# Attention phase: bias tiles produced in pairs every second step with a longer lead, an eight-slot bias scratch, and separate semaphores for Q and K loads

A Trainium2 kernel in raw Bass, reviewed for correctness before it was run.

## The reference

~~~python
import numpy as np
import jax
import jax.numpy as jnp
def _softmax(x, axis=-1):
    return jax.nn.softmax(x, axis=axis)
def _gelu(x):
    return jax.nn.gelu(x, approximate=True)
def _silu(x):
    return jax.nn.silu(x)
def _sigmoid(x):
    return jax.nn.sigmoid(x)
def _layernorm(x, axis=-1, eps=1e-05):
    m = jnp.mean(x, axis=axis, keepdims=True)
    v = jnp.var(x, axis=axis, keepdims=True)
    return (x - m) / jnp.sqrt(v + eps)
def _scatter_add(tgt, idx, src, axis=0):
    return tgt.at[idx].add(src)
def _segment_sum(src, seg, n):
    return jax.ops.segment_sum(src, seg, n)
kernel_name = 'mk_seq_postln_d1_jaxref_r4_cf2db9'
def setup_inputs(seed: int=0):
    np.random.seed(seed)
    _w = jnp.asarray
    def _L0_attn_setup():
        import jax, jax.numpy as jnp
        import numpy as np
        B, L, D, H = (4, 256, 256, 16)
        HD = D // H
        MAX_LEN = 256
        SCALE = HD ** 0.5
        def _rel_idx(seq_len):
            r = jnp.arange(seq_len)
            dist = r[None, :] - r[:, None]
            return jnp.clip(dist, -MAX_LEN, MAX_LEN) + MAX_LEN
        key = jax.random.key(seed)
        ks = jax.random.split(key, 7)
        sd = 1.0 / np.sqrt(D)
        x = jax.random.normal(ks[0], (B, L, D), dtype=jnp.float32)
        Wq = jax.random.normal(ks[1], (D, D), dtype=jnp.float32) * sd
        Wk = jax.random.normal(ks[2], (D, D), dtype=jnp.float32) * sd
        Wv = jax.random.normal(ks[3], (D, D), dtype=jnp.float32) * sd
        Wo = jax.random.normal(ks[4], (D, D), dtype=jnp.float32) * sd
        pek = jax.random.normal(ks[5], (2 * MAX_LEN + 1, HD), dtype=jnp.float32) / np.sqrt(HD)
        pev = jax.random.normal(ks[6], (2 * MAX_LEN + 1, HD), dtype=jnp.float32) / np.sqrt(HD)
        return {'x': x, 'Wq': Wq, 'Wk': Wk, 'Wv': Wv, 'Wo': Wo, 'pek': pek, 'pev': pev}
    _L0_attn_in = _L0_attn_setup()
    def _L0_ffn_setup():
        import jax, jax.numpy as jnp
        import numpy as np
        DIM = 256
        HIDDEN = 768
        SCALE = 1.0 / 127.0
        def _dequant(w_int, dtype):
            return w_int.astype(dtype) * jnp.asarray(SCALE, dtype)
        key = jax.random.key(seed)
        k_x, k_g, k_u, k_d = jax.random.split(key, 4)
        x = jax.random.normal(k_x, (4, 512, DIM), dtype=jnp.float32)
        w_gate = jax.random.randint(k_g, (HIDDEN, DIM), -127, 128, dtype=jnp.int32)
        w_up = jax.random.randint(k_u, (HIDDEN, DIM), -127, 128, dtype=jnp.int32)
        w_down = jax.random.randint(k_d, (DIM, HIDDEN), -127, 128, dtype=jnp.int32)
        return {'x': x, 'w_gate': w_gate, 'w_up': w_up, 'w_down': w_down}
    _L0_ffn_in = _L0_ffn_setup()
    _d = {'L0_attn_x': _L0_attn_in['x'], 'L0_attn_Wq': _L0_attn_in['Wq'], 'L0_attn_Wk': _L0_attn_in['Wk'], 'L0_attn_Wv': _L0_attn_in['Wv'], 'L0_attn_Wo': _L0_attn_in['Wo'], 'L0_attn_pek': _L0_attn_in['pek'], 'L0_attn_pev': _L0_attn_in['pev'], 'L0_ffn_w_gate': _L0_ffn_in['w_gate'], 'L0_ffn_w_up': _L0_ffn_in['w_up'], 'L0_ffn_w_down': _L0_ffn_in['w_down']}
    _x0 = _d['L0_attn_x']
    _d['L0_attn_x'] = jax.random.normal(jax.random.fold_in(jax.random.key(seed), 1), (16, 1024, 256), dtype=_x0.dtype)
    del _x0
    return _d
def reference(L0_attn_x, L0_attn_Wq, L0_attn_Wk, L0_attn_Wv, L0_attn_Wo, L0_attn_pek, L0_attn_pev, L0_ffn_w_gate, L0_ffn_w_up, L0_ffn_w_down):
    def _L0_attn_ref(x, Wq, Wk, Wv, Wo, pek, pev):
        import jax, jax.numpy as jnp
        import numpy as np
        B, L, D, H = (4, 256, 256, 16)
        HD = D // H
        MAX_LEN = 256
        SCALE = HD ** 0.5
        def _rel_idx(seq_len):
            r = jnp.arange(seq_len)
            dist = r[None, :] - r[:, None]
            return jnp.clip(dist, -MAX_LEN, MAX_LEN) + MAX_LEN
        b, s, _ = x.shape
        def proj(W):
            return (x @ W.T).reshape(b, s, H, HD).transpose(0, 2, 1, 3)
        Q, K, V = (proj(Wq), proj(Wk), proj(Wv))
        scores = jnp.einsum('bhqd,bhkd->bhqk', Q, K) / SCALE
        idx = _rel_idx(s)
        rel_k = pek[idx]
        scores = scores + jnp.einsum('bhqd,qkd->bhqk', Q, rel_k) / SCALE
        causal = jnp.tril(jnp.ones((s, s), dtype=bool))
        scores = jnp.where(causal[None, None], scores, -jnp.inf)
        attn = jax.nn.softmax(scores, axis=-1)
        out = jnp.einsum('bhqk,bhkd->bhqd', attn, V)
        rel_v = pev[idx]
        out = out + jnp.einsum('bhqk,qkd->bhqd', attn, rel_v)
        out = out.transpose(0, 2, 1, 3).reshape(b, s, D)
        return out @ Wo.T
    def _L0_ffn_ref(x, w_gate, w_up, w_down):
        import jax, jax.numpy as jnp
        import numpy as np
        DIM = 256
        HIDDEN = 768
        SCALE = 1.0 / 127.0
        def _dequant(w_int, dtype):
            return w_int.astype(dtype) * jnp.asarray(SCALE, dtype)
        wg = _dequant(w_gate, x.dtype)
        wu = _dequant(w_up, x.dtype)
        wd = _dequant(w_down, x.dtype)
        gate = jnp.einsum('bsd,hd->bsh', x, wg)
        up = jnp.einsum('bsd,hd->bsh', x, wu)
        h = jax.nn.silu(gate) * up
        return jnp.einsum('bsh,dh->bsd', h, wd)
    x = L0_attn_x
    x = _layernorm(x + _L0_attn_ref(x, L0_attn_Wq, L0_attn_Wk, L0_attn_Wv, L0_attn_Wo, L0_attn_pek, L0_attn_pev), axis=-1)
    x = _layernorm(x + _L0_ffn_ref(x, L0_ffn_w_gate, L0_ffn_w_up, L0_ffn_w_down), axis=-1)
    return x
_drawn_inputs = setup_inputs
def setup_inputs(seed=0):
    import zlib
    import numpy as np
    out = dict(_drawn_inputs(seed))
    spreads = {}
    factors = {}
    for name, (base, spread) in spreads.items():
        noise = np.random.default_rng([zlib.crc32(name.encode()), seed]).standard_normal(out[name].shape)
        drawn = base * np.exp(spread * noise) if base else spread * noise
        out[name] = jnp.asarray(drawn.astype(out[name].dtype))
    for name, factor in factors.items():
        out[name] = (out[name] * factor).astype(out[name].dtype)
    return out
~~~

## The kernel before

This version passed the check below.

Parts that the change does not touch are left out, as marked.

~~~python
from contextlib import ExitStack
import concourse.bass as bass
from concourse import mybir
ALU = mybir.AluOpType
ACT = mybir.ActivationFunctionType
F32 = mybir.dt.float32
BF16 = mybir.dt.bfloat16
I32 = mybir.dt.int32
AX = mybir.AxisListType
P = 128
HD = 16
MAXD = 256
GRP = 4
CHUNK = 512
CT = CHUNK // P
TERMS_Q = (0, 1, 2, 0, 1, 0)
TERMS_K = (2, 1, 0, 1, 0, 0)
RUNS = ((0, 3, 0), (3, 2, 0), (5, 1, 0)), ((0, 3, 0), (3, 2, 1), (5, 1, 2))
ROWS = HD * len(TERMS_Q)
NEG = -1.0e30
BIG = 3.0e38
EPS = 1e-5
W_SCALE = 1.0 / 127.0
BAND = MAXD + P
ROW = GRP * MAXD
WIDE = ROW + P
# ... lines 27 to 36 left out
def project(nc, x, wq, wk, wv, pek, pev, qk_scr, v_scr):
# ... lines 38 to 40 left out
    with ExitStack() as ctx:
        sb = lambda n, s, d=F32: ctx.enter_context(nc.sbuf_tensor(n, s, d))
        ps = lambda n, s: ctx.enter_context(nc.psum_tensor(n, s, F32))
        sem = lambda n: ctx.enter_context(nc.semaphore(n))
# ... lines 45 to 72 left out
        def _(sp):
            for i, w in enumerate((wq, wk, wv)):
                sp.dma_start(w_in[:, i], w.rearrange("(t p) d -> p t d", p=P)).then_inc(w_loaded, 16)
            for g in range(2):
                by_row = bass.AP(pek.tensor, pek.offset, [[1, HD], [0, GRP], [1, 1]])
                sp.dma_start(pe0[g * P // 2:(g + 1) * P // 2, :], by_row).then_inc(w_loaded, 16)
            sp.dma_start(pv0[:, :], pev[0:1, :].to_broadcast([P, HD])).then_inc(w_loaded, 16)
            def load(r, j):
                sp.dma_start(x_in[:, j], x[r, j * CHUNK:(j + 1) * CHUNK, :]
# ... lines 82 to 167 left out
        def _(act):
            for n in range(6):
                act.wait_ge(w_tr, n + 1)
                dst, src = w_t[:, n // 2, n % 2], tr_ps[:, n % 2, 0:dim]
                if n < 4:
                    dst = dst.rearrange("p (g d h) -> p g h d", d=HD, h=GRP)
                    src = src.rearrange("p (g h d) -> p g h d", d=HD, h=GRP)
                act.activation(dst, src, ACT.Copy).then_inc(w_ready, 1)
            def take_x(r, j):
                for c in range(2):
# ... lines 178 to 180 left out
            def body(r, first, last):
                for j in range(2):
# ... lines 183 to 187 left out
                    for m in range(4):
# ... lines 189 to 192 left out
                        if m < 2:
                            act.activation(full[:, m % 2], pr_ps[:, m % 2], ACT.Copy, scale=float(HD) ** -0.5) \
                                .then_inc(full_ready, 1)
                        else:
                            act.activation(full[:, m % 2], pr_ps[:, m % 2], ACT.Identity, bias=pe0[:, 0:1]) \
                                .then_inc(full_ready, 1)
                        if m:
# ... lines 200 to 207 left out
        def _(dve):
            dve.wait_ge(w_loaded, 16 * 6)
            dve.wait_ge(v_pad, 1)
            def body(r, first, last):
                for j in range(2):
# ... lines 213 to 222 left out
                            .then_inc(rest_ready, 1)
                    for h in range(2):
                        dve.wait_ge(v_mm, 2 * (2 * r + j) + h + 1)
                        if j or not first:
                            dve.wait_ge(v_saved[h], 16 * 4 * (2 * r + j))
                        dve.tensor_tensor(
                            v_out[:, h, :, :, 0:HD].rearrange("p t h c -> p (t h) c"),
                            v_ps[:, h].rearrange("p t (h c) -> p (t h) c", c=HD),
                            pv0[:, :].unsqueeze(1).to_broadcast([P, 2 * dim // HD, HD]), ALU.add).then_inc(v_ready, 1)
            peeled(dve, n_iter, body)
def attention(nc, qk_scr, v_scr, pek, pev, attn):
    n_iter, groups, width, seq = attn.shape
    QB = seq // P
    TILES = 2 * QB
    RING = 3
    LEAD = 4
    DEPTH = 5
    SET = 5
    VW = 2 * HD
    assert QB == 8 and groups == 2 and width == GRP * VW and BAND == 3 * P
    B_OLD, B_RAW, B_OWN, B_STEP = 0, ROW - P, 2 * ROW, ROW
    BIAS_W = B_OWN + GRP * MAXD
    X_OLD, X_RAW, X_OWN, X_STEP = 0, WIDE, ROW + WIDE + BAND, WIDE + P
    PROB_W = X_OWN + GRP * MAXD
    with ExitStack() as ctx:
        sb = lambda n, s, d=F32: ctx.enter_context(nc.sbuf_tensor(n, s, d))
        ps = lambda n, s: ctx.enter_context(nc.psum_tensor(n, s, F32))
        sem = lambda n: ctx.enter_context(nc.semaphore(n))
        sem2 = lambda n: [sem(f"{n}{i}") for i in range(2)]
        bias_scr = nc.dram_tensor("bias_scr", (4, P + P * WIDE), F32).ap()
        prob_scr = nc.dram_tensor("prob_scr", (4, P * WIDE), F32).ap()
        ident = sb("a_ident", [P, P])
        pk_in = sb("a_pk_in", [HD, MAXD + 1])
        pk_diff = sb("a_pk_diff", [HD, MAXD])
        pk_rest = sb("a_pk_rest", [HD, MAXD])
        pk_parts = sb("a_pk_parts", [HD, 3, MAXD], BF16)
        pk = sb("a_pk", [P, MAXD], BF16)
        pv_in = sb("a_pv_in", [P, 2, HD])
        pv_0 = sb("a_pv_0", [P, HD])
        pv = sb("a_pv", [P, 2, VW])
        q_s = sb("a_q", [P, 2, GRP, seq], BF16)
        k_s = sb("a_k", [P, 2, GRP, seq], BF16)
        v_s = sb("a_v", [P, 2, QB, GRP, VW])
        b_out = sb("a_b_out", [P, 2, GRP, MAXD])
        bias = sb("a_bias", [P, 3, BIAS_W])
        neg_s = sb("a_neg_s", [P, 2, BAND])
        far_neg = sb("a_far_neg", [P, GRP])
        neg_max = sb("a_neg_max", [P, GRP])
        far = [sb(f"a_far{i}", [P, GRP, n * P]) for i, n in enumerate((QB - 3, 1))]
        prob = sb("a_prob", [P, 3, PROB_W])
        wide0 = sb("a_wide0", [P, P + GRP * P])
        older = sb("a_older", [P, GRP + 1, P])
        none = sb("a_none", [P, GRP + 1, P])
        p_t = [sb(f"a_p_t{i}", [P, GRP, n * P]) for i, n in enumerate((QB, QB // 2))]
        band = sb("a_band", [P, 2, GRP, MAXD])
        band_t = sb("a_band_t", [P, 2, GRP, MAXD])
        o_t = sb("a_o_t", [P, 2, P])
        s_ps = ps("a_s_ps", [P, 2, seq])
        t_ps = ps("a_t_ps", [P, RING, 512])
        o_ps = ps("a_o_ps", [P, 512])
        id_zero, id_ready, set_ready = sem("a_id_zero"), sem("a_id_ready"), sem("a_set_ready")
        pe_loaded, pk_step, pk_placed, pv_ready = sem("a_pe_loaded"), sem("a_pk_step"), sem("a_pk_placed"), sem("a_pv_ready")
        pad_saved = sem("a_pad_saved")
        pool_turn, dve_turn = sem("a_pool_turn"), sem("a_dve_turn")
        qk_loaded, v_loaded = sem2("a_qk_loaded"), sem2("a_v_loaded")
        b_mm, b_evac = sem("a_b_mm"), sem("a_b_evac")
        b_saved, b_loaded = sem2("a_b_saved"), [sem(f"a_b_loaded{i}") for i in range(3)]
        qk_mm, far_max, max_ready, exp_ready = sem("a_qk_mm"), sem("a_far_max"), sem("a_max_ready"), sem("a_exp_ready")
        old_masked, own_masked = sem("a_old_masked"), sem("a_own_masked")
        older_ready, wide_ready = sem("a_older_ready"), sem("a_wide_ready")
        p_saved, p_loaded = [sem(f"a_p_saved{i}") for i in range(4)], sem2("a_p_loaded")
        t_mm, r_mm = sem("a_t_mm"), sem("a_r_mm")
        t_evac = {"act": sem("a_t_evac_act"), "dve": sem("a_t_evac_dve")}
        r_evac = sem2("a_r_evac")
        pv_mm, o_mm, o_evac = sem("a_pv_mm"), sem("a_o_mm"), sem("a_o_evac")
        stored = sem2("a_stored")
        block = ctx.enter_context(nc.Block())
        BIAS_SLOTS = (0, 2)
        P_LAG = 6
        BAND_SLOTS = ((1, 3), (2, 3))
        VALUE_SLOTS = ((0, 3), (1, 3), (2, 3))
        REL_SLOT = (3, 3)
        LOADS = ((0, 0), (1, 0)), ((0, 1), (0, 2)), ((1, 1), (1, 2))
        ORDER = (7, 3, 6, 2, 5, 1, 4, 0)
        def q_block(k):
            return ORDER[k % QB]
        def near(qb):
            return min(qb + 1, 3)
        def spread(first, step, n):
            return bass.AP(first.tensor, first.offset, [first.ap[0], [step, n], first.ap[-1]])
        def slots(tile, at, n):
            return spread(tile[:, at:at + P], MAXD, n)
        def slot3(r, k):
            return (TILES * r + k) % 3
        def third(r, k):
            return 16 * ((TILES * r + k) // 3 + 1)
        def near_bias(r, k, h, n):
            at = B_OLD + h * MAXD + (3 - n) * B_STEP
            return spread(bias[:, slot3(r, k), at:at + P], B_STEP, n)
        def near_prob(r, k, h, n):
            if q_block(k) == 0:
                return wide0[:, (h + 1) * P:(h + 2) * P].unsqueeze(1)
            at = X_OLD + h * MAXD + (3 - n) * X_STEP
            return spread(prob[:, slot3(r, k), at:at + P], X_STEP, n)
        def prob_block(r, k, h, b):
            qb = q_block(k)
            if qb == 0:
                return wide0[:, (h + 1) * P:(h + 2) * P]
            if b <= qb - 3:
                return far[k % 2][:, h, b * P:(b + 1) * P]
            at = X_OLD + h * MAXD + (b - qb + 2) * X_STEP
            return prob[:, slot3(r, k), at:at + P]
        def wide_prob(r, k):
            return prob[:, slot3(r, k), X_RAW:X_RAW + WIDE] if q_block(k) else wide0[:, :]
        def run_of(qb):
            return ROW if qb else GRP * P
        def moved_bias(k):
            return b_out[:, k % 2].rearrange("p h j -> p (h j)")[:, 0:run_of(q_block(k))]
        def moved_band(k):
            return band[:, k % 2].rearrange("p h j -> p (h j)")[:, 0:run_of(q_block(k))]
        def band_block(k, h, n):
            if q_block(k) == 0:
                return moved_band(k)[:, h * P:(h + 1) * P]
            return band[:, k % 2, h, n * P:(n + 1) * P]
        def first_j(qb):
            return P if qb == 0 else 0
        def upto(per_tile, r, k):
            whole = sum(per_tile(q_block(t)) for t in range(TILES))
            return r * whole + (k // TILES) * whole + sum(per_tile(q_block(t)) for t in range(k % TILES))
        def t_banks(qb):
            return [range(b, min(b + 4, qb + 1)) for b in range(0, qb + 1, 4)]
        def t_engine(qb, u, i):
            return ("dve", "act")[i if qb >= 4 else u % 2]
        def band_engine(i):
            return ("dve", "act")[i]
        def t_done(eng, r, k, u, i):
            banks = lambda qb: [(h, b) for h in range(GRP) for b in range(len(t_banks(qb))) if t_engine(qb, h, b) == eng]
            of_tile = banks(q_block(k))
            return upto(lambda qb: len(banks(qb)), r, k) + (len(of_tile) if i < 0 else of_tile.index((u, i)) + 1)
        def t_made(r, k, u):
            return upto(lambda qb: GRP * len(t_banks(qb)), r, k) + (u + 1) * len(t_banks(q_block(k)))
        def pair(r, k):
            return 16 * (QB * r + k // 2 + 1)
        def quad(r, k):
            return 16 * (QB // 2 * r + k // 4 + 1)
        def valid(kk, first, last):
            return (kk >= 0 or not first) and (kk < TILES or not last)
        def plan(k, first, last):
            jobs = []
            ok = lambda kk: valid(kk, first, last)
            for u in range(GRP):
                if ok(k + LEAD) and u in BIAS_SLOTS:
                    jobs.append(("bias", u, k + LEAD, BIAS_SLOTS.index(u), None))
                kp, head = k + (u - P_LAG) // GRP, (u - P_LAG) % GRP
                if ok(kp):
                    jobs += [("p", u, kp, i, head) for i in range(len(t_banks(q_block(kp))))]
                for i, (at, back) in enumerate(BAND_SLOTS):
                    if u == at and ok(k - back):
                        jobs.append(("band", u, k - back, i, None))
            return jobs
        def bank_user_before(k, pos, first, last):
            users = plan(k, first, last)[pos % RING:pos:RING]
            back = 0
            while not users and back < 4:
                back += 1
                users = plan(k - back, first, last)[pos % RING::RING]
            return users[-1] if users else None
        def wait_evac(eng, r, job):
            kind, _, kk, i, head = job
            if kind == "band":
                eng.wait_ge(r_evac[i], TILES * r + kk + 1)
            elif kind == "p":
                who = t_engine(q_block(kk), head, i)
                eng.wait_ge(t_evac[who], t_done(who, r, kk, head, i))
            else:
                eng.wait_ge(b_evac, 2 * (TILES * r + kk) + i + 1)
        def steps(first, last):
            return range(-LEAD if first else 0, TILES + (DEPTH - 1 if last else 0))
        def ahead(k, u, last):
            k, u = k + (u + 1) // GRP, (u + 1) % GRP
            return (k, u) if k >= 0 and (k < TILES or not last) else None
        def read_out(eng, copy, name, r, k, u, first, last):
            for pos, (kind, uu, kk, i, head) in enumerate(plan(k, first, last)):
                if uu != u:
                    continue
                par, bank, j = kk % 2, t_ps[:, pos % RING], first_j(q_block(kk))
                by_head = bank.rearrange("p (h j) -> p h j", h=2)[:, :, j:]
                if kind == "p" and t_engine(q_block(kk), head, i) == name:
                    blocks = t_banks(q_block(kk))[i]
                    eng.wait_ge(t_mm, t_made(r, kk, head) - len(t_banks(q_block(kk))) + i + 1)
                    if valid(kk - 2, first, last):
                        eng.wait_ge(pv_mm, TILES * r + kk - 1)
                    copy(p_t[par][:, head, blocks[0] * P:(blocks[-1] + 1) * P], bank[:, 0:len(blocks) * P]) \
                        .then_inc(t_evac[name], 1)
                if kind == "band" and band_engine(i) == name:
                    eng.wait_ge(r_mm, 2 * (TILES * r + kk) + i + 1)
                    if valid(kk - 2, first, last):
                        eng.wait_ge(o_mm, TILES * r + kk - 1)
                    copy(band_t[:, par, 2 * i:2 * i + 2, j:], by_head).then_inc(r_evac[i], 1)
                if kind == "bias" and name == "act":
                    eng.wait_ge(b_mm, 2 * (TILES * r + kk) + i + 1)
                    if i == 0 and valid(kk - 2, first, last):
                        eng.wait_ge(b_saved[par], pair(r, kk - 2))
                    half = run_of(q_block(kk)) // 2
                    dst = moved_bias(kk)[:, i * half:(i + 1) * half].rearrange("p (h j) -> p h j", h=2)
                    copy(dst, by_head).then_inc(b_evac, 1)
        @block.sync
        def _(sp):
            sp.dma_start(pk_in[:, :], pek[0:MAXD + 1, :].rearrange("j d -> d j"),
                         allow_slow_non_contiguous=True).then_inc(pe_loaded, 16)
            sp.dma_start(pv_in[:, :, :], pev[1:MAXD + 1, :].rearrange("(b p) d -> p b d", p=P)).then_inc(pe_loaded, 16)
            sp.dma_start(pv_0[:, :], pev[0:1, :].to_broadcast([P, HD])).then_inc(pe_loaded, 16)
            def load_qk(r, g, some=((0, 0), (1, 0), (0, 1), (0, 2), (1, 1), (1, 2))):
                for which, n in some:
                    first, count, at = RUNS[which][n]
                    rows = qk_scr[which, r, g].rearrange("s (d h) t -> (s d) (h t)", h=GRP)
                    dst = (q_s, k_s)[which][first * HD:(first + count) * HD, g].rearrange("p h t -> p (h t)")
                    sp.dma_start(dst, rows[at * HD:(at + count) * HD, :]).then_inc(qk_loaded[g], 16)
            def load_v(r, g):
                sp.dma_start(v_s[:, g].rearrange("p b h c -> p b (h c)"),
                             v_scr[2 * r + g].rearrange("(b p) c -> p b c", p=P)).then_inc(v_loaded[g], 16)
            load_qk(0, 0)
            load_v(0, 0)
            sp.wait_ge(pk_step, 5)
            for i, part in enumerate(TERMS_K):
                sp.dma_start(pk[i * HD:(i + 1) * HD, :], pk_parts[:, part]).then_inc(pk_placed, 16)
            sp.wait_ge(set_ready, SET)
            for slot in range(4):
                sp.dma_start(bias_scr[slot:slot + 1, 0:P], wide0[0:1, 0:P]).then_inc(pad_saved, 16)
                pads = bias_scr[slot, P:P + P * WIDE].rearrange("(q c) -> q c", c=WIDE)[:, ROW:WIDE]
                sp.dma_start(pads, wide0[:, 0:P]).then_inc(pad_saved, 16)
            sp.wait_ge(pad_saved, 16 * 8)
            def body(r, first, last):
                r_prev, r_next = r - 1, r + 1
                for k in steps(first, last):
                    ok = lambda kk: valid(kk, first, last)
                    T = TILES * r + k
                    if k >= 0 and ok(k - 2):
                        par = k % 2
                        if ok(k - 4):
                            sp.wait_ge(r_mm, 2 * (T - 4) + 2)
                        sp.wait_ge(set_ready, SET)
                        sp.wait_ge(p_saved[(k - 2) % 4], quad(r, k - 2))
                        n = run_of(q_block(k - 2))
                        src = bass.AP(prob_scr.tensor, (k - 2) % 4 * P * WIDE + 1, [[n + P + 1, P], [1, n]])
                        sp.dma_start(moved_band(k - 2), src).then_inc(p_loaded[par], 16)
                    if k >= 0 and ok(k - 1):
                        sp.wait_ge(wide_ready, T)
                        n = run_of(q_block(k - 1)) + P
                        rows = prob_scr[(k - 1) % 4, 0:P * n].rearrange("(q c) -> q c", c=n)
                        sp.dma_start(rows, wide_prob(r, k - 1)).then_inc(p_saved[(k - 1) % 4], 16)
                    if k + 2 >= 0 and ok(k + 2):
                        par, slot = slot3(r, k + 2), (k + 2) % 4
                        if ok(k - 1):
                            sp.wait_ge(max_ready, 4 * T)
                            sp.wait_ge(set_ready, SET)
                        sp.wait_ge(b_saved[k % 2], pair(r, k + 2))
                        qb = q_block(k + 2)
                        n, at = (WIDE, P - 1) if qb else (GRP * P, 2 * P - 1)
                        src = bass.AP(bias_scr.tensor, slot * (P + P * WIDE) + at, [[run_of(qb) + P - 1, P], [1, n]])
                        sp.dma_start(bias[:, par, B_RAW:B_RAW + n], src).then_inc(b_loaded[par], 16)
                    if ok(k + LEAD):
                        par = (k + LEAD) % 2
                        sp.wait_ge(b_evac, 2 * TILES * r + 2 * (k + LEAD) + 2)
                        n = run_of(q_block(k + LEAD))
                        rows = bias_scr[(k + LEAD) % 4, P:P + P * (n + P)].rearrange("(q c) -> q c", c=n + P)
                        sp.dma_start(rows[:, 0:n], moved_bias(k + LEAD)).then_inc(b_saved[par], 16)
                    g_next = k // QB + 1
                    if 0 <= k < TILES and (g_next == 1 or not last):
                        if k % QB == 0:
                            if ok(k - 1):
                                sp.wait_ge(qk_mm, 4 * TILES * r + 4 * k)
                        if k % QB < len(LOADS):
                            load_qk(r_next if g_next == 2 else r, g_next % 2, LOADS[k % QB])
                        if k % QB == 4:
                            if ok(k - 5):
                                sp.wait_ge(o_mm, T - 4)
                            load_v(r_next if g_next == 2 else r, g_next % 2)
                    if k >= 0 and ok(k - 4):
                        par = k % 2
                        qb, g = q_block(k - 4), ((k - 4) % TILES) // QB
                        sp.wait_ge(o_evac, T - 3)
                        row = attn[r_prev if k < 4 else r]
                        sp.dma_start(row[g, :, qb * P:(qb + 1) * P], o_t[:, par]).then_inc(stored[par], 16)
            written_out(n_iter, body)
            for par in range(2):
                sp.wait_ge(stored[par], 16 * QB * n_iter)
                sp.wait_ge(b_saved[par], 16 * QB * n_iter)
            for slot in range(4):
                sp.wait_ge(p_saved[slot], 16 * QB // 2 * n_iter)
        @block.gpsimd
        def _(pool):
            fills = ((pv[:, :, HD:VW], 0.0), (prob[:, :, :], 0.0), (wide0[:, :], 0.0), (older[:, :, :], 0.0),
                     (none[:, :, :], 0.0))
            for n, (tile, number) in enumerate(fills):
# ... lines 518 to 527 left out
            def widen(r, k, first, last):
                qb, T, p = q_block(k), TILES * r + k, prob[:, slot3(r, k)]
                pool.wait_ge(exp_ready, 4 * T + 4)
                if valid(k - 1, first, last):
# ... lines 532 to 536 left out
                if qb >= 2:
                    pool.affine_select(out=older[:, 0:GRP], in_=slots(p, X_OLD, GRP), compare_op=ALU.is_gt,
                                       fill=zero, base=0, pattern=per_head, channel_multiplier=-1).then_inc(older_ready, 1)
                    pool.wait_ge(older_ready, upto(lambda b: int(b >= 2), r, k) + 1)
                pool.tensor_tensor(slots(p, X_RAW, GRP + 1), (older if qb >= 2 else none)[:, :, :],
                                   slots(p, X_OWN - MAXD, GRP + 1), ALU.add).then_inc(wide_ready, 1)
            def mask(r, k):
                par, qb = slot3(r, k), q_block(k)
                pool.wait_ge(b_loaded[par], third(r, k))
                pool.sem_inc(pool_turn, 1)
                if qb >= 2:
                    pool.affine_select(out=slots(bias[:, par], B_OLD, GRP), in_=slots(bias[:, par], B_RAW, GRP),
                                       compare_op=ALU.is_gt, fill=zero, base=0, pattern=per_head, channel_multiplier=-1) \
                        .then_inc(old_masked, 1)
                raw = slots(bias[:, par], B_RAW + MAXD, GRP) if qb else spread(bias[:, par, B_RAW:B_RAW + P], P, GRP)
                pool.affine_select(out=slots(bias[:, par], B_OWN, GRP), in_=raw,
                                   compare_op=ALU.is_ge, fill=neg, base=0, pattern=[[0, GRP], [-1, P]],
                                   channel_multiplier=1).then_inc(own_masked, 1)
            def body(r, first, last):
                for k in steps(first, last):
                    if k >= 0 and valid(k - 1, first, last):
                        widen(r, k - 1, first, last)
                    if k + 1 >= 0 and valid(k + 1, first, last):
                        mask(r, k + 1)
            written_out(n_iter, body)
        @block.tensor
        def _(pe):
            pe.wait_ge(id_ready, 1)
            pe.wait_ge(pk_placed, 16 * len(TERMS_K))
            pe.wait_ge(pv_ready, 1)
            def scores(r, k, u, first, last):
                g, qb = (k // QB) % 2, q_block(k)
                unit = 4 * (TILES * r + k) + u
                if not (first and 4 * k + u < 2):
                    pe.wait_ge(exp_ready, unit - 1)
                for c in range(0, (qb + 1) * P, 512):
                    e = min(c + 512, (qb + 1) * P)
                    mm = pe.matmul(s_ps[:, u % 2, c:e], q_s[0:ROWS, g, u, qb * P:(qb + 1) * P],
                                   k_s[0:ROWS, g, u, c:e], start=True, stop=True)
                mm.then_inc(qk_mm, 1)
            def biases(r, k, c, bank):
                g, qb = (k // QB) % 2, q_block(k)
                if k % QB == 0 and c == 0:
                    pe.wait_ge(qk_loaded[g], 16 * 6 * (r + k // TILES + 1))
                j = first_j(qb)
                for h in range(2):
                    mm = pe.matmul(bank[:, h * MAXD + j:(h + 1) * MAXD],
                                   q_s[0:ROWS, g, 2 * c + h, qb * P:(qb + 1) * P], pk[0:ROWS, j:],
                                   start=(h == 0), stop=True, skip_group_check=True)
                mm.then_inc(b_mm, 1)
            def values(r, k, part, first, last):
                g, qb, par = (k // QB) % 2, q_block(k), k % 2
                n = len(VALUE_SLOTS)
                if part == 0:
                    for name in ("act", "dve"):
                        pe.wait_ge(t_evac[name], t_done(name, r, k, 0, -1))
                    if k % QB == 0:
                        pe.wait_ge(v_loaded[g], 16 * (r + k // TILES + 1))
                    if valid(k - 1, first, last):
                        pe.wait_ge(o_evac, TILES * r + k)
                for j in range((qb + 1) * part // n, (qb + 1) * (part + 1) // n):
                    for h in range(GRP):
                        mm = pe.matmul(o_ps[h * VW:(h + 1) * VW, 0:P], v_s[:, g, j, h],
                                       p_t[par][:, h, j * P:(j + 1) * P], start=(j == 0), stop=False)
                if part == n - 1:
                    mm.then_inc(pv_mm, 1)
            def relative(r, k):
                par = k % 2
                for i in range(2):
                    pe.wait_ge(r_evac[i], TILES * r + k + 1)
                for n in range(first_j(q_block(k)) // P, 2):
                    for h in range(GRP):
                        mm = pe.matmul(o_ps[h * VW:(h + 1) * VW, 0:P], pv[:, n], band_t[:, par, h, n * P:(n + 1) * P],
                                       start=False, stop=(n == 1))
                mm.then_inc(o_mm, 1)
            def body(r, first, last):
                for k in steps(first, last):
                    ok = lambda kk: valid(kk, first, last)
                    jobs = plan(k, first, last)
                    for u in range(GRP):
                        if ahead(k, u, last):
                            scores(r, *ahead(k, u, last), first, last)
                        at, back = VALUE_SLOTS[-1]
                        if u == at and ok(k - back) and k >= 0:
                            values(r, k - back, len(VALUE_SLOTS) - 1, first, last)
                        for pos, job in enumerate(jobs):
                            kind, uu, kk, i, head = job
                            if uu != u:
# ... lines 625 to 627 left out
                            if before:
                                wait_evac(pe, r, before)
                            if kind == "bias":
                                biases(r, kk, i, bank)
                            elif kind == "p":
                                pe.wait_ge(exp_ready, 4 * (TILES * r + kk) + head + 1)
                                for n, b in enumerate(t_banks(q_block(kk))[i]):
                                    mm = pe.transpose(bank[:, n * P:(n + 1) * P],
                                                      prob_block(r, kk, head, b), ident[:, :])
                                mm.then_inc(t_mm, 1)
                            else:
                                pe.wait_ge(p_loaded[kk % 2], pair(r, kk))
                                for n in range(4):
# ... lines 641 to 644 left out
                                mm.then_inc(r_mm, 1)
                        if u == REL_SLOT[0] and ok(k - 3) and k >= 0:
                            relative(r, k - 3)
                        for part, (at, back) in enumerate(VALUE_SLOTS[:-1]):
                            if u == at and ok(k - back) and k >= 0:
                                values(r, k - back, part, first, last)
            written_out(n_iter, body)
        @block.scalar
        def _(act):
            act.wait_ge(set_ready, SET)
            def body(r, first, last):
                for k in steps(first, last):
                    ok = lambda kk: valid(kk, first, last)
                    T = TILES * r + k
                    for u in range(GRP):
                        if 0 <= k < TILES:
                            par, qb = k % 2, q_block(k)
                            lo = max(0, qb - 2) * P
                            w = (qb + 1) * P - lo
                            if ok(k - 2):
                                act.wait_ge(t_mm, t_made(r, k - 2, u))
                            if u == 0 and ok(k - 3):
                                act.wait_ge(p_saved[(k - 3) % 4], quad(r, k - 3))
                            act.wait_ge(max_ready, 4 * T + u + 1)
                            e = act.activation(near_prob(r, k, u, near(qb)),
                                               neg_s[:, u % 2, 0:w].rearrange("p (b c) -> p b c", c=P), ACT.Exp,
                                               bias=neg_max[:, u:u + 1], scale=-1.0)
                            if lo:
                                e = act.activation(far[par][:, u, 0:lo], s_ps[:, u % 2, 0:lo], ACT.Exp,
                                                   bias=neg_max[:, u:u + 1])
                            e.then_inc(exp_ready, 1)
                        read_out(act, lambda o, i: act.activation(o, i, ACT.Copy), "act", r, k, u, first, last)
                        if u == REL_SLOT[0] and ok(k - 3) and k >= 0:
                            act.wait_ge(o_mm, T - 2)
                            if ok(k - 5):
                                act.wait_ge(stored[(k - 3) % 2], pair(r, k - 5))
                            act.activation(o_t[:, (k - 3) % 2], o_ps[:, 0:P], ACT.Copy).then_inc(o_evac, 1)
            written_out(n_iter, body)
        @block.vector
        def _(dve):
            dve.wait_ge(pe_loaded, 16 * 3)
            dve.wait_ge(set_ready, SET)
            dve.tensor_scalar(pk_diff[:, :], pk_in[:, 1:MAXD + 1], pk_in[:, 0:1], None, ALU.subtract).then_inc(pk_step, 1)
            dve.tensor_tensor(pv[:, :, 0:HD], pv_in[:, :, :], pv_0[:, :].unsqueeze(1).to_broadcast([P, 2, HD]),
                              ALU.subtract).then_inc(pv_ready, 1)
            dve.wait_ge(pk_step, 1)
# ... lines 691 to 717 left out
            def body(r, first, last):
                for k in steps(first, last):
                    ok = lambda kk: valid(kk, first, last)
                    T = TILES * r + k
# ... lines 722 to 726 left out
def feed_forward(nc, x, attn, wo, wg, wu, wd, out):
    nb, seq, dim = x.shape
    hid = wg.shape[0]
    HC = hid // P
# ... lines 731 to 733 left out
    with ExitStack() as ctx:
        sb = lambda n, s, d=F32: ctx.enter_context(nc.sbuf_tensor(n, s, d))
        ps = lambda n, s: ctx.enter_context(nc.psum_tensor(n, s, F32))
        sem = lambda n: ctx.enter_context(nc.semaphore(n))
# ... lines 738 to 780 left out
        LN_STEPS = 10
# ... lines 782 to 922 left out
        def _(act):
            for n, (dst, pieces) in enumerate(weight_jobs()):
                act.wait_ge(w_tr, n + 1)
                act.activation(dst, tr_ps[:, n % 2, 0:P * len(pieces)], ACT.Copy).then_inc(w_ready, 1)
            def take(mm, ready, dst, c):
                for k in range(2):
                    act.wait_ge(mm, 2 * c + k + 1)
                    act.activation(dst[:, k], tr_ps[:, k], ACT.Copy).then_inc(ready, 1)
            take(zt_mm, zt_ready, z_t, 0)
            def body(r, first, last):
# ... lines 933 to 944 left out
        def _(dve):
            dve.wait_ge(w_loaded, 16 * 4)
            for src in (w_int[:, 0], w_int[:, 1], wd_int):
                src = src[:, :, :]
                dve.tensor_scalar(src.bitcast(F32), src, W_SCALE, None, ALU.mult).then_inc(w_cast, 1)
            def residual(mm, taken, dst, other, c):
                for b in range(2):
                    dve.wait_ge(mm, 2 * c + b + 1)
                    dve.tensor_tensor(dst[:, 2 * b:2 * b + 2], other[:, 2 * b:2 * b + 2], y_ps[:, b], ALU.add) \
                        .then_inc(taken, 1)
            def norm(k, c, src, taken, dst, meanwhile=None):
                dve.wait_ge(taken, 2 * c + 2)
                for t in range(CT):
# ... lines 958 to 1001 left out
def build(nc, x, wq, wk, wv, wo, pek, pev, wg, wu, wd, out):
    nb, seq, dim = x.shape
    qk_scr = nc.dram_tensor("qk_scr", (2, nb * 2, 2, 3, P // 2, seq), BF16).ap()
    v_scr = nc.dram_tensor("v_scr", (nb * 4, seq, GRP * 2 * HD), F32).ap()
    attn = nc.dram_tensor("attn_scr", (nb * 2, 2, P, seq), F32).ap()
# ... lines 1007 to 1009 left out
_INS = ["L0_attn_x", "L0_attn_Wq", "L0_attn_Wk", "L0_attn_Wv", "L0_attn_Wo", "L0_attn_pek", "L0_attn_pev",
        "L0_ffn_w_gate", "L0_ffn_w_up", "L0_ffn_w_down"]
def kernel(**inputs):
# ... lines 1013 to 1018 left out
    for name in _INS:
        a = _np.ascontiguousarray(inputs[name])
        arrays[f"in_{name}"] = a
        args.append(nc.dram_tensor(f"in_{name}", a.shape, _mybir.dt.from_np(a.dtype), kind="ExternalInput").ap())
    out = nc.dram_tensor("out_0", inputs["L0_attn_x"].shape, _mybir.dt.float32, kind="ExternalOutput").ap()
# ... lines 1024 to 1027 left out
~~~

## The change

The change regroups the relative-position bias work of the attention phase. The bias products of two query tiles are now made together on odd steps, five and six tiles ahead, where before one tile was made per step. The DRAM scratch grows to eight slots, so each slot always serves the same query block and keeps one row pitch and fixed padding. Q and K loads get separate semaphores and all Q runs load first, so bias products need only Q while scores wait for K.

~~~diff
--- before.py
+++ after.py
@@ -234,10 +234,11 @@
     n_iter, groups, width, seq = attn.shape
     QB = seq // P
     TILES = 2 * QB
     RING = 3
-    LEAD = 4
+    LEAD = 5
     DEPTH = 5
+    BIAS_SLOTS = 8
     SET = 5
     VW = 2 * HD
     assert QB == 8 and groups == 2 and width == GRP * VW and BAND == 3 * P
     B_OLD, B_RAW, B_OWN, B_STEP = 0, ROW - P, 2 * ROW, ROW
@@ -248,9 +249,9 @@
         sb = lambda n, s, d=F32: ctx.enter_context(nc.sbuf_tensor(n, s, d))
         ps = lambda n, s: ctx.enter_context(nc.psum_tensor(n, s, F32))
         sem = lambda n: ctx.enter_context(nc.semaphore(n))
         sem2 = lambda n: [sem(f"{n}{i}") for i in range(2)]
-        bias_scr = nc.dram_tensor("bias_scr", (4, P + P * WIDE), F32).ap()
+        bias_scr = nc.dram_tensor("bias_scr", (BIAS_SLOTS, P + P * WIDE), F32).ap()
         prob_scr = nc.dram_tensor("prob_scr", (4, P * WIDE), F32).ap()
         ident = sb("a_ident", [P, P])
         pk_in = sb("a_pk_in", [HD, MAXD + 1])
         pk_diff = sb("a_pk_diff", [HD, MAXD])
@@ -283,9 +284,9 @@
         id_zero, id_ready, set_ready = sem("a_id_zero"), sem("a_id_ready"), sem("a_set_ready")
         pe_loaded, pk_step, pk_placed, pv_ready = sem("a_pe_loaded"), sem("a_pk_step"), sem("a_pk_placed"), sem("a_pv_ready")
         pad_saved = sem("a_pad_saved")
         pool_turn, dve_turn = sem("a_pool_turn"), sem("a_dve_turn")
-        qk_loaded, v_loaded = sem2("a_qk_loaded"), sem2("a_v_loaded")
+        q_loaded, k_loaded, v_loaded = sem2("a_q_loaded"), sem2("a_k_loaded"), sem2("a_v_loaded")
         b_mm, b_evac = sem("a_b_mm"), sem("a_b_evac")
         b_saved, b_loaded = sem2("a_b_saved"), [sem(f"a_b_loaded{i}") for i in range(3)]
         qk_mm, far_max, max_ready, exp_ready = sem("a_qk_mm"), sem("a_far_max"), sem("a_max_ready"), sem("a_exp_ready")
         old_masked, own_masked = sem("a_old_masked"), sem("a_own_masked")
@@ -296,14 +297,13 @@
         r_evac = sem2("a_r_evac")
         pv_mm, o_mm, o_evac = sem("a_pv_mm"), sem("a_o_mm"), sem("a_o_evac")
         stored = sem2("a_stored")
         block = ctx.enter_context(nc.Block())
-        BIAS_SLOTS = (0, 2)
         P_LAG = 6
         BAND_SLOTS = ((1, 3), (2, 3))
         VALUE_SLOTS = ((0, 3), (1, 3), (2, 3))
         REL_SLOT = (3, 3)
-        LOADS = ((0, 0), (1, 0)), ((0, 1), (0, 2)), ((1, 1), (1, 2))
+        LOADS = ((0, 0), (0, 1), (0, 2)), ((1, 0), (1, 1)), ((1, 2),)
         ORDER = (7, 3, 6, 2, 5, 1, 4, 0)
         def q_block(k):
             return ORDER[k % QB]
         def near(qb):
@@ -366,14 +366,15 @@
         def quad(r, k):
             return 16 * (QB // 2 * r + k // 4 + 1)
         def valid(kk, first, last):
             return (kk >= 0 or not first) and (kk < TILES or not last)
+        def bias_jobs(k):
+            return ((0, k + LEAD, 0), (1, k + LEAD, 1), (2, k + LEAD + 1, 0), (3, k + LEAD + 1, 1)) if k % 2 else ()
         def plan(k, first, last):
             jobs = []
             ok = lambda kk: valid(kk, first, last)
             for u in range(GRP):
-                if ok(k + LEAD) and u in BIAS_SLOTS:
-                    jobs.append(("bias", u, k + LEAD, BIAS_SLOTS.index(u), None))
+                jobs += [("bias", u, kb, c, None) for at, kb, c in bias_jobs(k) if at == u and ok(kb)]
                 kp, head = k + (u - P_LAG) // GRP, (u - P_LAG) % GRP
                 if ok(kp):
                     jobs += [("p", u, kp, i, head) for i in range(len(t_banks(q_block(kp))))]
                 for i, (at, back) in enumerate(BAND_SLOTS):
@@ -436,9 +437,9 @@
                 for which, n in some:
                     first, count, at = RUNS[which][n]
                     rows = qk_scr[which, r, g].rearrange("s (d h) t -> (s d) (h t)", h=GRP)
                     dst = (q_s, k_s)[which][first * HD:(first + count) * HD, g].rearrange("p h t -> p (h t)")
-                    sp.dma_start(dst, rows[at * HD:(at + count) * HD, :]).then_inc(qk_loaded[g], 16)
+                    sp.dma_start(dst, rows[at * HD:(at + count) * HD, :]).then_inc((q_loaded, k_loaded)[which][g], 16)
             def load_v(r, g):
                 sp.dma_start(v_s[:, g].rearrange("p b h c -> p b (h c)"),
                              v_scr[2 * r + g].rearrange("(b p) c -> p b c", p=P)).then_inc(v_loaded[g], 16)
             load_qk(0, 0)
@@ -446,13 +447,19 @@
             sp.wait_ge(pk_step, 5)
             for i, part in enumerate(TERMS_K):
                 sp.dma_start(pk[i * HD:(i + 1) * HD, :], pk_parts[:, part]).then_inc(pk_placed, 16)
             sp.wait_ge(set_ready, SET)
-            for slot in range(4):
+            for slot in range(BIAS_SLOTS):
                 sp.dma_start(bias_scr[slot:slot + 1, 0:P], wide0[0:1, 0:P]).then_inc(pad_saved, 16)
-                pads = bias_scr[slot, P:P + P * WIDE].rearrange("(q c) -> q c", c=WIDE)[:, ROW:WIDE]
-                sp.dma_start(pads, wide0[:, 0:P]).then_inc(pad_saved, 16)
-            sp.wait_ge(pad_saved, 16 * 8)
+                begin = 0 if q_block(slot) == 0 else ROW
+                pads = bias_scr[slot, P:P + P * WIDE].rearrange("(q c) -> q c", c=WIDE)[:, begin:WIDE]
+                sp.dma_start(pads, prob[:, 0, begin:WIDE]).then_inc(pad_saved, 16)
+            sp.wait_ge(pad_saved, 16 * 2 * BIAS_SLOTS)
+            def save_bias(r, kb):
+                sp.wait_ge(b_evac, 2 * (TILES * r + kb) + 2)
+                n = run_of(q_block(kb))
+                rows = bias_scr[kb % BIAS_SLOTS, P:P + P * (n + P)].rearrange("(q c) -> q c", c=n + P)
+                sp.dma_start(rows[:, 0:n], moved_bias(kb)).then_inc(b_saved[kb % 2], 16)
             def body(r, first, last):
                 r_prev, r_next = r - 1, r + 1
                 for k in steps(first, last):
                     ok = lambda kk: valid(kk, first, last)
@@ -471,23 +478,19 @@
                         n = run_of(q_block(k - 1)) + P
                         rows = prob_scr[(k - 1) % 4, 0:P * n].rearrange("(q c) -> q c", c=n)
                         sp.dma_start(rows, wide_prob(r, k - 1)).then_inc(p_saved[(k - 1) % 4], 16)
                     if k + 2 >= 0 and ok(k + 2):
-                        par, slot = slot3(r, k + 2), (k + 2) % 4
+                        par, slot = slot3(r, k + 2), (k + 2) % BIAS_SLOTS
                         if ok(k - 1):
                             sp.wait_ge(max_ready, 4 * T)
                             sp.wait_ge(set_ready, SET)
                         sp.wait_ge(b_saved[k % 2], pair(r, k + 2))
                         qb = q_block(k + 2)
                         n, at = (WIDE, P - 1) if qb else (GRP * P, 2 * P - 1)
                         src = bass.AP(bias_scr.tensor, slot * (P + P * WIDE) + at, [[run_of(qb) + P - 1, P], [1, n]])
                         sp.dma_start(bias[:, par, B_RAW:B_RAW + n], src).then_inc(b_loaded[par], 16)
-                    if ok(k + LEAD):
-                        par = (k + LEAD) % 2
-                        sp.wait_ge(b_evac, 2 * TILES * r + 2 * (k + LEAD) + 2)
-                        n = run_of(q_block(k + LEAD))
-                        rows = bias_scr[(k + LEAD) % 4, P:P + P * (n + P)].rearrange("(q c) -> q c", c=n + P)
-                        sp.dma_start(rows[:, 0:n], moved_bias(k + LEAD)).then_inc(b_saved[par], 16)
+                    if k % 2 and ok(k + LEAD):
+                        save_bias(r, k + LEAD)
                     g_next = k // QB + 1
                     if 0 <= k < TILES and (g_next == 1 or not last):
                         if k % QB == 0:
                             if ok(k - 1):
@@ -497,8 +500,10 @@
                         if k % QB == 4:
                             if ok(k - 5):
                                 sp.wait_ge(o_mm, T - 4)
                             load_v(r_next if g_next == 2 else r, g_next % 2)
+                    if k % 2 and ok(k + LEAD + 1):
+                        save_bias(r, k + LEAD + 1)
                     if k >= 0 and ok(k - 4):
                         par = k % 2
                         qb, g = q_block(k - 4), ((k - 4) % TILES) // QB
                         sp.wait_ge(o_evac, T - 3)
@@ -566,8 +571,10 @@
             pe.wait_ge(pv_ready, 1)
             def scores(r, k, u, first, last):
                 g, qb = (k // QB) % 2, q_block(k)
                 unit = 4 * (TILES * r + k) + u
+                if k % QB == 0 and u == 0:
+                    pe.wait_ge(k_loaded[g], 16 * 3 * (r + k // TILES + 1))
                 if not (first and 4 * k + u < 2):
                     pe.wait_ge(exp_ready, unit - 1)
                 for c in range(0, (qb + 1) * P, 512):
                     e = min(c + 512, (qb + 1) * P)
@@ -576,9 +583,9 @@
                 mm.then_inc(qk_mm, 1)
             def biases(r, k, c, bank):
                 g, qb = (k // QB) % 2, q_block(k)
                 if k % QB == 0 and c == 0:
-                    pe.wait_ge(qk_loaded[g], 16 * 6 * (r + k // TILES + 1))
+                    pe.wait_ge(q_loaded[g], 16 * 3 * (r + k // TILES + 1))
                 j = first_j(qb)
                 for h in range(2):
                     mm = pe.matmul(bank[:, h * MAXD + j:(h + 1) * MAXD],
                                    q_s[0:ROWS, g, 2 * c + h, qb * P:(qb + 1) * P], pk[0:ROWS, j:],
~~~

## The check

The check is the build for the chip, then a run in the instruction-level simulator with its race detector on. The run must end, and the outputs must be finite and agree with the reference within bounds. The ways it can end:

A. it passes
B. a data race: two accesses to the same memory (SBUF, PSUM or DRAM) that nothing orders, a PSUM bank conflict among them
C. a semaphore race: a wait that different increments can meet, or an increment or clear that is not ordered with a wait and can change what the wait sees
D. deadlock or hang: instructions wait on each other for ever, whether the build finds the cycle, the simulator stops, or the run times out
E. NaN or inf turns up in an output or on the way
F. wrong values: finite, but they differ from the reference by more than the check allows
G. a read of memory that was never written or still holds another tile's data, or an access out of bounds
H. the build refuses the kernel: no space, an operand or instruction that the hardware rules do not allow, or a check of the builder such as low-precision accumulation
I. the chip stops the program with an error

## The review, before the run

Riskiest first: the new schedule, then the scratch slots, then the split loads.

**Job coverage.** `bias_jobs(k)` is non-empty only for odd k. The first trip starts at k = -5, and Python gives `-5 % 2 == 1`. Steps -5, -3 and -1 make tiles 0 to 5, step 1 makes 6 and 7, and step 15 makes 20 and 21, which are tiles 4 and 5 of the next trip. `ok(kb)` drops tiles at or above 16 in the last trip. PE, ACT and SP all see tiles in ascending order, so `2 * (TILES * r + kk) + i + 1` still matches `b_mm` and `b_evac`.

**Transpose banks.** An odd steady step has 12 jobs and an even one 8, over 3 banks. `bank_user_before` reads the same `plan`. In the first trip empty steps alternate with 4-job steps, so looking back 4 is enough. On odd k, tile k-2 has qb < 4 (one bank) and tile k-1 has qb >= 4 (two). The tightest reuse is band 1 at position 8, which takes the bank of the bias at position 5 in the same u. ACT drains that bias first, after an exp whose scores PE issued one u earlier, so there is no cycle. DVE at u = 2 depends on ACT at u = 1, as in the old plan.

**`b_out`, two buffers.** ACT waits `b_saved[par]` for tile kk-2 before overwriting. That save was issued two steps earlier, for both members of the pair. SP's second save at step k waits for ACT at (k, 3). ACT at step k waits for nothing that SP issues at or after that point. Tile k-4's store follows the save but is first needed by ACT at (k+1, 3).

**`b_saved` counts (least trusted).** SP loads tile k+2 after waiting `pair(r, k + 2)`, yet the save of tile k+4 on the same semaphore may already be in flight. Could its increments fill the earlier count? No. That save waits `b_evac` of tile k+4, and ACT made that evacuation only after seeing the full count for tile k+2. The two saves never overlap. Totals stay at 8 saves per parity per trip, matching the final wait.

**`bias_scr` reuse.** Tile kb overwrites the slot of kb-8, loaded at step kb-10. The save comes at step kb-5 or kb-6, after SP has passed `max_ready >= 4 * T`. That covers the DVE use of tile kb-8, hence its mask and its load. Both writer and reader use `% BIAS_SLOTS`, and 16 tiles per trip keep the mapping fixed.

**Scratch padding.** `ORDER[7]` is 0, so only slot 7 uses pitch 640, and it is zeroed over its full 1152-wide rows. Its read ends at 255 + 639·127 + 511 = 81919. The other slots start at 127 and end at 147455, below 147584, covered by the front pad, row data and column pads. The pads land only where `affine_select` masks or, for query block 1, in a block that nothing reads. The source `prob[:, 0, begin:WIDE]` is zero-filled before `set_ready`, and PROB_W is 3584. ACT's first write to it follows `pad_saved` through save, load, mask and max. The wait 16·2·8 matches 16 DMAs.

**Q and K loads.** Each group has three runs of each, 48 increments. Buffer 0 holds 48(r+1) before trip r and 48(r+2) after its reload. Tile 16 asks for 48(r+2), and tile 8 asks for 48(r+1) on buffer 1. Q loads at k % 8 == 0, three steps before its first bias use. K finishes issuing at k % 8 == 2, well before scores at (7, 3). The `qk_mm` wait at k % 8 == 0 frees both old buffers. Earlier bias matmuls precede those scores on PE, and each score tile follows its own bias on PE, so Q is covered.

**Start and resources.** SP, PE, ACT and Pool guard k < 0 in visible code. The DVE body is hidden but unchanged, and already ran negative steps. Two more semaphores bring the phase to 48. SBUF and PSUM are unchanged, as are dtypes and arithmetic.

Chances: A 88%, B 3%, C 3%, D 3%, E 0.5%, F 1%, G 1%, H 0.5%, I 0%.
Forecast: A.

## The result

The version passed the check. It also gave the right result on a Trainium2 chip.

## An earlier try

An earlier version of this change produced NaN or inf:

~~~text
NonfiniteError: bias_scr has 7281 nan elements, 11.10992431640625%
~~~

From that version to this one:

~~~diff
--- before.py
+++ after.py
@@ -444,20 +444,21 @@
                              v_scr[2 * r + g].rearrange("(b p) c -> p b c", p=P)).then_inc(v_loaded[g], 16)
             load_qk(0, 0)
             load_v(0, 0)
             sp.wait_ge(pk_step, 5)
             for i, part in enumerate(TERMS_K):
                 sp.dma_start(pk[i * HD:(i + 1) * HD, :], pk_parts[:, part]).then_inc(pk_placed, 16)
             sp.wait_ge(set_ready, SET)
             for slot in range(BIAS_SLOTS):
                 sp.dma_start(bias_scr[slot:slot + 1, 0:P], wide0[0:1, 0:P]).then_inc(pad_saved, 16)
-                pads = bias_scr[slot, P:P + P * WIDE].rearrange("(q c) -> q c", c=WIDE)[:, ROW:WIDE]
-                sp.dma_start(pads, wide0[:, 0:P]).then_inc(pad_saved, 16)
+                begin = 0 if q_block(slot) == 0 else ROW
+                pads = bias_scr[slot, P:P + P * WIDE].rearrange("(q c) -> q c", c=WIDE)[:, begin:WIDE]
+                sp.dma_start(pads, prob[:, 0, begin:WIDE]).then_inc(pad_saved, 16)
             sp.wait_ge(pad_saved, 16 * 2 * BIAS_SLOTS)
             def save_bias(r, kb):
                 sp.wait_ge(b_evac, 2 * (TILES * r + kb) + 2)
                 n = run_of(q_block(kb))
                 rows = bias_scr[kb % BIAS_SLOTS, P:P + P * (n + P)].rearrange("(q c) -> q c", c=n + P)
                 sp.dma_start(rows[:, 0:n], moved_bias(kb)).then_inc(b_saved[kb % 2], 16)
             def body(r, first, last):
                 r_prev, r_next = r - 1, r + 1
                 for k in steps(first, last):
~~~

## Which parts matter

Each of these was run through the same check:

- the change without its part at lines 475 to 489 (from `par, slot = slot3(r, k + 2), (k + 2) % 4`) of the kernel before: failed with a data race ("RaceCondition: Single-core race (core 0) / WRITE(bias_scr) without proper synchronization with prior op WRITE(bias_scr) that updates a_b_saved1 to 16, but this WRITE only waited on a_b_saved1 >= 0. Both are SDMA packets (numbered per (queue, engine) ring, over the whole run, in the order their producers registered them): prior is packets on HWDGE queue of SP (qSPDynamicHW) engines 0,1,2,3,4,5,6,7,8,9,10,11,12,13,14,15 (#583 on engine 0); current is packets on HWDGE queue of SP (qSPDynamicHW) engines 0,1,2,3,4,5,6,7,8,9,10,11,12,13,14,15 (#584 on engine 0")

## Why

**Scratch padding.** The earlier try decides this place. It differs from the passing version in the padding lines alone, and it stopped with "bias_scr has 7281 nan elements, 11.10992431640625%".

7281 is that share of 65536, and 65536 is 128 × 512. That is the read for query block 0, whose load has `n = GRP*P` = 512.

`ORDER[7]` is 0, so with eight slots only slot 7 serves block 0. `save_bias` writes 512 of every 640 elements there. The load steps by 639, so partition q reads 127 − q elements of the gap behind its row, which sums to 8128.

The old padding sat at pitch 1152, in columns 1024 to 1151. It meets those gaps only where 5q + 4 ≡ 8 (mod 9), that is q = 8, 17, …, 125. There it covers 847 elements, and 8128 − 847 = 7281, the printed count.

In the kernel before, slot 3 of four served tile 3 (block 2, pitch 1152) and then tile 7 (block 0). Tile 3's rows and the pads had already written the bytes in the gaps. Making each slot single-purpose removed that hidden initialisation.

`begin = 0 if q_block(slot) == 0 else ROW` restores it: slot 7 is zeroed over full rows. The read ends at 81919 of 147584. The wider source, `prob[:, 0, begin:WIDE]`, is zero after `set_ready`, and `pad_saved` holds the loop back.

The gap values lie in head 3 at column j > q, where `affine_select` with `is_ge` puts `neg`. The NaN was met in `bias_scr`, before the mask could matter.

**One save per tile.** The run without lines 475 to 489 restores the save of tile k + 5 on every step, and `% 4` in that save and in the load, but keeps the later `save_bias(r, k + LEAD + 1)`. Counted from `steps`, the first trip saves tiles 0 and 1 at k = −5. At k = −4 it saves tile 1 again, to the same slot on the same semaphore. This fits the reported pair of writes: the prior raises `a_b_saved1` to 16, the current waited on `a_b_saved1 >= 0`.

In the passing version both saves are under `k % 2`, so each tile is saved once and the counts in `pair` stay true.

**Two saves on one `b_saved`.** Except for the first two tiles, which have no earlier save of their parity, ACT starts the evacuation of tile kk only after `eng.wait_ge(b_saved[par], pair(r, kk - 2))`, and the save waits for `b_evac`. Saves of one parity therefore never overlap. Without that wait, a later save's increments could fill an earlier count (not run).

**Slot reuse.** Tile kb overwrites the slot of kb − 8, which is loaded at step kb − 10. The save comes at kb − 6 or kb − 5, after `sp.wait_ge(max_ready, 4 * T)` has covered tile kb − 8. With four slots, the second save of an odd step k would write tile k + 6 into the slot of tile k + 2, whose load was issued in that same step and not waited for (not run).

**Q and K.** Three runs each give 48 per fill, matching `16 * 3 * (...)`. Scores take the `k_loaded` wait before they read K.

**Not settled.** No run isolates the eight slots, the longer lead or the split semaphores. The run without a part failed on its double save, so it says nothing about slot reuse. Most of the vector engine's body is left out above.

## On a chip

The version also gave the right result on a Trainium2 chip, so for the inputs run there nothing remains open on values; other timings of the DMAs rest on the waits in the code. No run shows what a chip would have done with the earlier try: its NaN came from scratch that had not been written, and by the code those columns are masked afterwards.

## The review in hindsight

The forecast was right. The step that carried most weight was "only slot 7 uses pitch 640, and it is zeroed over its full 1152-wide rows", followed by the end of the read at 81919. That is the place where the earlier try failed, and the review checked pitch, slot and source together.

The argument for `b_saved` also holds: it found two saves that share a semaphore and named ACT's wait as what keeps them apart.

One weakness is real but small. The review gave its least trust to the `b_saved` counts, while the earlier try broke at the padding. It stated that slot 7 is zeroed but not why this became necessary: the four-slot version had its gaps filled by tile 3 at the wider pitch. The review also left its claim about where the pads land without numbers.

## What to carry to other kernels

When a ring of scratch slots grows so that each slot gets one user, check which bytes were written only because another user shared the slot. For each slot, work out the written columns at its own row pitch and compare them with the span of the skewed read, including columns that a later mask throws away. When a producer is regrouped into pairs, count the writes per item over the first steps: a leftover single save next to a new paired one can write the same slot twice. Where two DMAs can be in flight on one semaphore and a wait counts only the earlier one, find the wait that keeps them apart, since "DMA: Bandwidth & Descriptors" of the Trainium skill says a later one's increments can satisfy an earlier wait.
